# A change to a kernel

A Trainium2 kernel in raw Bass. Each change is traced through the code before it is run; then its result is given, and at the end why.

## The inputs

From the reference program:

~~~python
kernel_name = 'mk_gnn_resnorm_d1_gnn_r8_4a25e2'
_drawn_inputs = setup_inputs
def setup_inputs(seed: int=0):
    np.random.seed(seed)
    _w = jnp.asarray
    def _rec_inputs():
        import jax
        import jax.numpy as jnp
        _gk = jax.random.key(seed)
        x = -0.0005121 + 1.001 * jax.random.normal(jax.random.fold_in(_gk, 1), (12500, 64), jnp.float32)
        src = jax.random.randint(jax.random.fold_in(_gk, 2), (400000,), 0, 12500, jnp.int32)
        dst = jnp.minimum((12500 * jax.random.uniform(jax.random.fold_in(_gk, 3), (400000,)) ** 2.0).astype(jnp.int32), 99999)
        _o = jnp.argsort(dst, stable=True)
        src = src[_o]
        dst = dst[_o]
        edge_attr_64 = -8.16379e-05 + 0.999858 * jax.random.normal(jax.random.fold_in(_gk, 12), (400000, 64), jnp.float32)
        return (x, src, dst, edge_attr_64)
    x, src, dst, edge_attr_64 = _rec_inputs()
    def _L0_gnn_setup():
        import jax, jax.numpy as jnp
        import numpy as np
        N_NODES = 6250
        N_EDGES = 200000
        HID = 64
        key = jax.random.key(seed)
        ks = jax.random.split(key, 8)
        node_feat = jax.random.normal(ks[0], (N_NODES, HID), dtype=jnp.float32)
        edge_feat = jax.random.normal(ks[1], (N_EDGES, HID), dtype=jnp.float32)
        src = jax.random.randint(ks[2], (N_EDGES,), 0, N_NODES, dtype=jnp.int32)
        dst = jax.random.randint(ks[3], (N_EDGES,), 0, N_NODES, dtype=jnp.int32)
        s1 = 1.0 / np.sqrt(HID)
        s2 = 1.0 / np.sqrt(2 * HID)
        W1 = jax.random.uniform(ks[4], (HID, 2 * HID), jnp.float32, -s1, s1)
        b1 = jax.random.uniform(ks[5], (2 * HID,), jnp.float32, -s1, s1)
        W2 = jax.random.uniform(ks[6], (2 * HID, HID), jnp.float32, -s2, s2)
        b2 = jax.random.uniform(ks[7], (HID,), jnp.float32, -s2, s2)
        return {'node_feat': node_feat, 'edge_feat': edge_feat, 'src': src, 'dst': dst, 'W1': W1, 'b1': b1, 'W2': W2, 'b2': b2}
    _L0_gnn_all = _L0_gnn_setup()
    _L0_gnn_in = {k: v for k, v in _L0_gnn_all.items() if k in ('W1', 'b1', 'W2', 'b2')}
    del _L0_gnn_all
    return {'x': x, 'src': src, 'dst': dst, 'edge_attr_64': edge_attr_64, 'L0_gnn_W1': _L0_gnn_in['W1'], 'L0_gnn_b1': _L0_gnn_in['b1'], 'L0_gnn_W2': _L0_gnn_in['W2'], 'L0_gnn_b2': _L0_gnn_in['b2']}
def setup_inputs(seed=0):
    import zlib
    import numpy as np
    out = dict(_drawn_inputs(seed))
    spreads = {}
    factors = {'L0_gnn_b1': 3.143}
    for name, (base, spread) in spreads.items():
        noise = np.random.default_rng([zlib.crc32(name.encode()), seed]).standard_normal(out[name].shape)
        drawn = base * np.exp(spread * noise) if base else spread * noise
        out[name] = jnp.asarray(drawn.astype(out[name].dtype))
    for name, factor in factors.items():
        out[name] = (out[name] * factor).astype(out[name].dtype)
    return out
~~~

## The kernel

This version passes the check below. Parts that the changes do not touch are left out, as marked.

~~~python
import math
import numpy as np
from collections import namedtuple
from contextlib import ExitStack
import concourse.bass as bass
from concourse import mybir
P = 128
LN_EPS = 1e-5
PARTS = 3
TOP = 256
CROWS = 86
FINE = 16
RARE = 1e-7
Unit = namedtuple("Unit", "first width nodes block row passes")
Slot = namedtuple("Slot", "group col n width key_cols pieces")
Piece = namedtuple("Piece", "unit at cols opens closes")
def rare_above(mean, cap):
    if mean >= cap:
        return False
    term, total, k = math.exp(-mean + (cap + 1) * math.log(mean) - math.lgamma(cap + 2)), 0.0, cap + 1
    while term > 1e-30:
        total, k = total + term, k + 1
        term *= mean / k
    return total <= RARE
def plan(n_nodes, n_edges, counted, hi):
    before = lambda n: n_edges * math.sqrt(min(n, n_nodes) / n_nodes)
    spread = lambda e: math.sqrt(e * (1 - e / n_edges))
    end = 1
    while before(end) - 5.5 * spread(before(end)) < counted:
        end += 1
    def runs(n, w):
        d, t = before(n + w) - before(n), 1
        while not rare_above(d, P * t - (FINE - 1)):
            t += 1
        return t
    units, windows, n, block, row = [], [], 0, 0, 0
    while n < end:
        best = None
        for w, nodes in ((1, 5), (2, 4), (3, 3), (4, 4)):
# ... lines 40 to 43 left out
        _, w, nodes, ts = best
        if row + nodes > P:
            block, row = block + 1, 0
        units.append(Unit(n, w, nodes, block, row, tuple(ts)))
        n, row = n + nodes, row + nodes
    passes = []
# ... lines 50 to 55 left out
    while at < len(passes):
        width, n = passes[at][2], 1
        while (at + n < len(passes) and (at + n) % P and passes[at + n][2] == width and n < 10
               and (n + 1) * width * hi <= 10 * hi):
            n += 1
        pieces = []
        for k in range(n):
            u, col, _, first, last = passes[at + k]
            if not pieces or pieces[-1].unit != u:
                pieces.append(Piece(u, k, [], first, False))
            pieces[-1].cols.append(col)
            pieces[-1] = pieces[-1]._replace(closes=last)
        slots.append(Slot(at // P, at % P, n, width, width * hi, pieces))
        at += n
    groups = -(-at // P)
    ranges = []
    for g in range(groups):
        low, high = windows[g * P][0], windows[min(at, g * P + P) - 1][0]
        a = math.floor((before(low) - 5.5 * spread(before(low))) / FINE) - 1
        b = math.ceil((before(high) + 5.5 * spread(before(high))) / FINE) + 1
        ranges.append((max(0, a), min(counted // FINE, b)))
    return units, slots, windows, ranges
def narrow_chunks(n_nodes, n_edges, chunk, wide, most):
    before = lambda n: n_edges * math.sqrt(min(n, n_nodes) / n_nodes)
    count = 0
    while count < most:
        at = chunk * (count + 1)
        node = math.ceil(n_nodes * ((at + 5.5 * math.sqrt(at * (1 - at / n_edges))) / n_edges) ** 2)
        mean = before(node + wide) - before(node + 1)
        tail = mean - chunk
        if tail <= 0 or math.exp(-tail * tail / (2 * mean)) > RARE:
            break
        count += 1
    return count
def within(value, top):
    return value if isinstance(value, int) else value.with_bounds(min_val=0, max_val=top)
def timeline(units, slots, groups, gathered, counted):
    cost = [x.n * (195 + 92 * x.width) + 500 for x in slots]
    S, total = len(slots), sum(cost)
    FIRST, LAST = 90.0, 36.0 + 7.2 * gathered + 1.4 * groups
    begin, run = [], 0
    for c in cost:
        begin.append(FIRST + (LAST - FIRST) * run / total)
        run += c
    chunk = (LAST - 36.0) / gathered
    gathers_at = [[] for _ in range(S + 1)]
    s = 0
    for g in range(5 * gathered):
        while s < S and begin[s] < 36.0 + chunk * g / 5:
            s += 1
        gathers_at[s].append(divmod(g, 5))
    jobs = [(36.0 + chunk * (k + 1.4) + 6.0, "gather", k) for k in range(gathered)]
    jobs += [(70.0 + (LAST - 70.0) * (i + .5) / counted, "count", i) for i in range(counted)]
    jobs.sort()
    jobs_at = [[] for _ in range(S + 1)]
    s = 0
    for place, (t, kind, i) in enumerate(jobs):
        while s < S and begin[s] < t:
            s += 1
        jobs_at[s].append((place, kind, i))
    return gathers_at, jobs_at
def build(nc, x, src, dst, edge_attr, w1, b1, w2, b2, out):
    f32, i32, i16, bf16 = mybir.dt.float32, mybir.dt.int32, mybir.dt.int16, mybir.dt.bfloat16
    f16 = mybir.dt.float16
    ALU, ACT, AX = mybir.AluOpType, mybir.ActivationFunctionType, mybir.AxisListType
    N, D = x.shape
    E = src.shape[0]
    HID = w1.shape[1]
    TILES = 5
    CHUNK = P * TILES
    NCH = E // CHUNK
    ROWS = NCH // TILES
    ROW = TILES * CHUNK
    RT = TILES * TILES
    CCH = CROWS * TILES
    GCH = NCH - CCH
    COUNTED = CCH * CHUNK
    assert NCH * CHUNK == E and ROWS * TILES == NCH and ROWS <= P
    SHIFT = 6
    WIN = 1 << SHIFT
    NWIN = -(-N // WIN)
    SLIM = WIN // 2
    NARROW_ROWS = narrow_chunks(N, E, CHUNK, SLIM, CCH) // TILES
    width_of = lambda kind, i: SLIM if kind == "count" and i < NARROW_ROWS * TILES else WIN
    HI = -(-N // P)
    LOG_P = P.bit_length() - 1
    FH = 8
    FN = FH * P
    FB = N // FN
    FREST = HI - FB * FH
    LAST = N - (HI - 1) * P
    AGG = max(HI * P, N + WIN)
    assert FB % 2 == 0 and FREST == 2 and FREST * P <= 512
    FINES = ROW // FINE
    CFINE = CROWS * FINES
    UNITS, SLOTS, WINDOWS, RANGES = plan(N, E, COUNTED, HI)
    NU, NS, GROUPS = len(UNITS), len(SLOTS), len(RANGES)
    BLOCKS = UNITS[-1].block + 1
    assert UNITS[-1].first + UNITS[-1].nodes <= N and BLOCKS >= 4 and GROUPS <= P
    SPAN = max(b - a for a, b in RANGES)
    REC = 3 * FINE
    RUN = P // FINE
    PAD = max(0, max(RANGES[r // P][1] + RUN * j + RUN for r, (_, _, j) in enumerate(WINDOWS)) - CFINE)
    assert PAD <= 5 * P
    DENSE = [u for u, x in enumerate(UNITS) if max(x.passes) * P > TOP]
    LIST = GROUPS * P
    BLOCK_UNITS = [[u for u, x in enumerate(UNITS) if x.block == b] for b in range(BLOCKS)]
    BLOCK_ROWS = [sum(UNITS[u].nodes for u in us) for us in BLOCK_UNITS]
    BLOCK_NODE = [UNITS[us[0]].first for us in BLOCK_UNITS]
    UNIT_END = {p.unit: s for s, x in enumerate(SLOTS) for p in x.pieces if p.closes}
    BLOCK_END = [UNIT_END[us[-1]] for us in BLOCK_UNITS]
    PIECES = [(s, k) for s, x in enumerate(SLOTS) for k in range(len(x.pieces))]
    SLOT_PIECES = [sum(len(x.pieces) for x in SLOTS[:s + 1]) for s in range(NS)]
    UNIT_PIECES = {SLOTS[s].pieces[k].unit: n + 1 for n, (s, k) in enumerate(PIECES)}
    BANKS = 3
    GROUP_FIRST = [next(s for s, x in enumerate(SLOTS) if x.group == g) for g in range(GROUPS)]
    GROUP_LAST = [max(s for s, x in enumerate(SLOTS) if x.group == g) for g in range(GROUPS)]
    GATHERS_AT, JOBS_AT = timeline(UNITS, SLOTS, GROUPS, GCH, CCH)
    PLACE = {(kind, i): place for jobs in JOBS_AT for place, kind, i in jobs}
    at_slots = lambda pairs: {s: [g for t, g in pairs if t == s] for s in {t for t, _ in pairs}}
    EARLY_GROUPS = 2
    later = range(EARLY_GROUPS, GROUPS)
    SEARCH_LOAD = at_slots([(max(0, GROUP_FIRST[g] - 18), g) for g in later])
    SEARCH = at_slots([(max(0, GROUP_FIRST[g] - 11), g) for g in later])
    SUBTRACT = at_slots([(max(0, GROUP_FIRST[g] - 5), g) for g in later])
    TURN_TABLE = at_slots([(max(0, GROUP_FIRST[g] - 6), g) for g in later])
    MULTIPLY, TURN_SUMS, ADD_SUMS = {}, {}, {}
    for b in range(BLOCKS):
        s0, s1 = BLOCK_END[b] + 2, (BLOCK_END[b + 1] - 1 if b + 1 < BLOCKS else NS)
        s0, n = min(s0, NS), max(1, s1 - s0)
        for k in range(n):
            MULTIPLY.setdefault(min(s0 + k, NS), []).append((b, HI * k // n, HI * (k + 1) // n))
        TURN_SUMS.setdefault(min(s0 + n + 1, NS), []).append(b)
        ADD_SUMS.setdefault(min(s0 + n + 3, NS), []).append(b)
    XC = PARTS * D + 1
    LAG = 2
    AT_REGS = 16
    OSLOTS = 4
    RING = 3
    TABLES = 3
    GSLOTS, XSLOTS, CSLOTS = 10, 3, 6
    edge_v = edge_attr.rearrange("(c p j) f -> c p (j f)", p=P, j=TILES)
    src_v = src.rearrange("(t e) -> t e", t=ROWS)
    dst_v = dst.rearrange("(t e) -> t e", t=ROWS)
    x_v = x[0:(HI - 1) * P, :].rearrange("(h p) f -> p h f", p=P)
    src_c = src.rearrange("(c p j) -> c p j", p=P, j=TILES)
    out_v = out[0:(HI - 1) * P, :].rearrange("(h p) f -> p h f", p=P)
    record_dram = nc.dram_tensor("edge_records", (CFINE + PAD, REC), i16, kind="Internal").ap()
    most_dram = nc.dram_tensor("fine_most", (CFINE,), i16, kind="Internal").ap()
    chunk_dram = nc.dram_tensor("chunk_rows", (2, NCH), i32, kind="Internal").ap()
    with ExitStack() as ctx:
        def sb(name, shape, dt=f32):
            return ctx.enter_context(nc.sbuf_tensor(name, shape, dt))
        def sem(name):
            return ctx.enter_context(nc.semaphore(name))
        ident = sb("ident", [P, P])
        ident_h = sb("ident_h", [P, P], f16)
        iota_row = sb("iota_row", [P, WIN])
        iota_key = sb("iota_key", [P, 4 * HI], f16)
        iota_lo = sb("iota_lo", [P, P], f16)
# ... lines 216 to 221 left out
        degrees = sb("degrees", [P, BLOCKS])
        over = sb("over", [P, len(DENSE) + TILES])
        rel_t = sb("rel_t", [P, NCH * TILES], i16)
        idx_t = sb("idx_t", [P, GCH * TILES], i32)
        idx_redo = sb("idx_redo", [P, TILES], i32)
# ... lines 227 to 272 left out
        XH = HI // 2
# ... lines 274 to 285 left out
        counted_ps = ctx.enter_context(nc.psum_tensor("counted_ps", [P, 2048], f32))
# ... lines 287 to 291 left out
        chunk_ps = [ctx.enter_context(nc.psum_tensor(f"chunk_ps{k}", [P, 512], f32)) for k in range(2)]
        sums_ps = ctx.enter_context(nc.psum_tensor("sums_ps", [P, 512], f32))
        turn_ps = ctx.enter_context(nc.psum_tensor("turn_ps", [P, 512], f32))
# ... lines 295 to 319 left out
        gathered = [sem(f"gathered{s}") for s in range(XSLOTS)]
        mixed = sem("mixed")
        marked, summed, added = sem("marked"), sem("summed"), sem("added")
# ... lines 323 to 334 left out
        TURNED = {"idx": (in_chunk(src_f), [count_ps[0][:, 0:512], count_ps[0][:, 512:1024]], 4),
                  "rel": (in_chunk(rel), [count_ps[1][:, 0:512], count_ps[1][:, 512:1024]], 4)}
        def turns(name):
            _, banks, per = TURNED[name]
            for g, k in enumerate(range(0, RT, per)):
                n = min(per, RT - k)
                yield k, n, banks[g % 2][:, 0:n * ROWS].rearrange("p (k t) -> p k t", k=n)
        NTURNS = {name: len(list(turns(name))) for name in TURNED}
        ADDED = {}
# ... lines 344 to 352 left out
        ALL_ADDED = len(ADDED)
        assert ALL_ADDED == NCH + BLOCKS
        LISTS = 0
# ... lines 356 to 365 left out
        NLISTS = 2 * len(runs_of) + 2
        CONSTS = 9
        @block.sync
        def _(sp):
            sp.dma_start(src_i, src_v).then_inc(src_in, 16)
            sp.dma_start(dst_i, dst_v).then_inc(dst_in, 16)
            def load_gathered(k):
                s = k % GSLOTS
                sp.dma_start(gmsg[:, s * TILES * D:(s + 1) * TILES * D], edge_v[CCH + k]).then_inc(gin[s], 16)
            def load_counted(i):
                s = i % CSLOTS
                sp.dma_start(cmsg[:, s * TILES * D:(s + 1) * TILES * D], edge_v[i]).then_inc(cin[s], 16)
            def load_most(g):
                a, b = RANGES[g]
                if g >= 2:
                    sp.wait_ge(searched, g - 1)
                sp.dma_start(most_b[g % 2][:, 0:b - a],
                             most_dram[a:b].rearrange("(o n) -> o n", o=1).broadcast_to([P, b - a])).then_inc(most_in[g % 2], 16)
# ... lines 384 to 399 left out
            sp.wait_ge(most_made, 1)
            sp.dma_start(most_dram.rearrange("(t k) -> t k", t=CROWS), most[0:CROWS, :]).then_inc(most_out, 16)
            sp.wait_ge(records_made, 2)
            sp.dma_start(record_dram[0:CFINE, :].rearrange("(t b) k -> t (b k)", t=CROWS),
                         counts[0][0:CROWS, 0:FINES * REC].bitcast(i16)).then_inc(records_out, 16)
            sp.wait_ge(most_out, 16)
            for g in range(EARLY_GROUPS):
# ... lines 407 to 409 left out
            sp.wait_ge(x_pad, 1)
            sp.dma_start(x_all[0:LAST, (HI - 1) * D:], x[(HI - 1) * P:, :]).then_inc(x_in, 16)
            sp.wait_ge(chunk_made, 2)
            sp.dma_start(chunk_dram.rearrange("k (t s) -> t k s", t=ROWS), chunk_out[:, :, :]).then_inc(chunk_out_done, 16)
# ... lines 414 to 417 left out
            for s in range(NS + 1):
                for g in SEARCH_LOAD.get(s, []):
                    load_most(g)
                for place, kind, i in JOBS_AT[s]:
                    after = i + (GSLOTS if kind == "gather" else CSLOTS)
                    if after < (GCH if kind == "gather" else CCH):
                        sp.wait_ge(summed, place + 1)
                        if kind == "gather":
                            load_gathered(after)
# ... lines 427 to 436 left out
            def load_x(b, k):
                sp.dma_start(x_res[k], x_v[:, bass.ds(within(b * FH, (FB - 1) * FH), FH), :]).then_inc(x_res_in[k], 16)
# ... lines 439 to 441 left out
            def store(b, k):
                sp.wait_ge(out_ready, b + 1)
                sp.dma_start(out_v[:, bass.ds(within(b * FH, (FB - 1) * FH), FH), :], outb[k]).then_inc(stored[k], 16)
# ... lines 445 to 450 left out
            sp.dma_start(x_res[0][:, 0, :], x_v[:, HI - 2, :]).then_inc(x_res_in[0], 16)
            sp.dma_start(x_res[0][0:LAST, 1, :], x[(HI - 1) * P:, :]).then_inc(x_res_in[0], 16)
            store(FB - 2, 0)
            store(FB - 1, 1)
            sp.wait_ge(out_ready, FB + 1)
            sp.dma_start(out_v[:, HI - 2, :], outb[0][:, 0, :]).then_inc(stored[0], 16)
            sp.dma_start(out[(HI - 1) * P:, :], outb[0][0:LAST, 1, :]).then_inc(stored[0], 16)
            sp.wait_ge(stored[0], 16 * (FB // 2 + 2))
            sp.wait_ge(stored[1], 16 * (FB // 2))
        @block.gpsimd
        def _(pool):
# ... lines 462 to 464 left out
            nc.gpsimd.affine_select(out=ident[:, :], in_=ident[:, :], compare_op=ALU.not_equal, fill=1.0, base=0,
                                    pattern=[[-1, P]], channel_multiplier=1).then_inc(idents_made, 1)
            def iota(to, pattern, base, done):
                nc.gpsimd.iota(to, pattern=pattern, base=base, channel_multiplier=0,
                               allow_small_or_imprecise_dtypes=True).then_inc(done, 1)
# ... lines 470 to 487 left out
            nc.gpsimd.memset(degrees[:, :], 0.0).then_inc(degrees_zeroed, 1)
            nc.gpsimd.memset(over[:, len(DENSE):], 0.0).then_inc(over_zeroed, 1)
            pool.wait_ge(lists_moved, 32)
            nc.gpsimd.memset(x_all[:, (HI - 1) * D:], 0.0).then_inc(x_pad, 1)
            def gather(k, j):
                t = k % XSLOTS
                if k >= XSLOTS and j == 0:
                    pool.wait_ge(mixed, k - XSLOTS + 1)
                at, of = t * TILES + j, k * TILES + j
                pool.indirect_dma_start(xmsg[:, at * D:(at + 1) * D], None, x,
                                        bass.IndirectOffsetOnAxis(ap=idx_t[:, of:of + 1], axis=0)
                                        ).then_inc(gathered[t], 16)
            def mix(k):
                s, t = k % GSLOTS, k % XSLOTS
                pool.wait_ge(gin[s], 16 * (k // GSLOTS + 1))
                pool.wait_ge(gathered[t], 16 * TILES * (k // XSLOTS + 1))
                to = gmsg[:, s * TILES * D:(s + 1) * TILES * D]
                nc.gpsimd.tensor_tensor(to, to, xmsg[:, t * TILES * D:(t + 1) * TILES * D], ALU.add).then_inc(mixed, 1)
            def load_records(g):
                pool.wait_ge(run_ready, g + 1)
                pool.wait_ge(records_out, 32)
                if g >= 2:
                    pool.wait_ge(tables_turned, g - 1)
                pool.indirect_dma_start(records[g % 2][:, :], None, record_dram,
                                        bass.IndirectOffsetOnAxis(ap=run_at[g % 2][:, 0:1], axis=0)
                                        ).then_inc(records_in[g % 2], 16)
# ... lines 514 to 527 left out
            with pool.If(0 < redo):
                nc.gpsimd.iota(win_start, pattern=[[WIN, NWIN]], base=0, channel_multiplier=0,
                               allow_small_or_imprecise_dtypes=True).then_inc(redo_iota, 1)
                with pool.Fori(32, 32 * NCH + 1, 32) as due:
                    pool.wait_ge(consts_made, CONSTS)
                    pool.wait_ge(redo_in, due)
                    for j in range(TILES):
                        pool.indirect_dma_start(gmsg[:, j * D:(j + 1) * D], None, x,
                                                bass.IndirectOffsetOnAxis(ap=idx_redo[:, j:j + 1], axis=0),
                                                compute_op=ALU.add).then_inc(redo_gathered, 16)
            def normalize(b, k, n=FH, first=False):
                pool.wait_ge(rstd_ready, b + 1)
                if not first:
                    pool.wait_ge(stored[k], b * 8 - 8 * k)
                nc.gpsimd.tensor_tensor(outb[k][:, 0:n, :], cen[k][:, 0:n, :],
                                        rstd[k][:, 0:n].unsqueeze(2).broadcast_to([P, n, D]),
                                        ALU.mult).then_inc(out_ready, 1)
# ... lines 545 to 551 left out
        def _(act):
            act.wait_ge(src_in, 16)
            nc.scalar.copy(src_f, src_i).then_inc(src_copied, 1)
            def part(h, k):
                if k == 0:
                    act.wait_ge(x_in, 32)
                else:
                    act.wait_ge(rest[h], k)
                nc.scalar.copy(x_part(h, k),
                               x_half[h].rearrange("p (h f) -> p h f", h=XH)).then_inc(parted[h][k], 1)
            for g, (k, n, ps) in enumerate(turns("idx")):
                act.wait_ge(turned["idx"], g + 1)
                nc.scalar.copy(idx_t[:, :].rearrange("p (t k) -> p k t", k=RT)[:, k:k + n, :],
                               ps[:, :, CROWS:ROWS]).then_inc(taken["idx"], 1)
            act.wait_ge(taken["rel"], NTURNS["rel"])
            act.wait_ge(records_made, 2)
            act.wait_ge(consts_made, CONSTS)
            nc.scalar.copy(agg[:, :], zeros_b[:, 0:1].broadcast_to([D, AGG])).then_inc(agg_zeroed, 1)
            def copy_tables(g):
                act.wait_ge(tables_turned, g + 1)
                if g >= TABLES:
                    act.wait_ge(slot_made, GROUP_LAST[g - TABLES] + 1)
                nc.scalar.activation(tables[g % TABLES][:, :, :], turn_ps[:, 0:2 * P].unsqueeze(2).broadcast_to([P, 2 * P, 2]),
                                     ACT.Relu, bias=zero[:, 0:1]).then_inc(tables_copied, 1)
# ... lines 576 to 582 left out
            def keep_unit(u):
# ... lines 584 to 594 left out
                to = counts[unit.block % 2][:, :].rearrange("p (h r) -> p h r", r=P)[:, :, unit.row:unit.row + unit.nodes]
                nc.scalar.copy(to, ps.rearrange("p (n h) -> p h n", h=HI)).then_inc(unit_kept, 1)
                if u in DENSE:
                    act.wait_ge(unit_kept, u + 1)
# ... lines 599 to 601 left out
            def copy_sums(b):
                n = BLOCK_ROWS[b]
                act.wait_ge(block_summed, b + 1)
                if b >= 1:
                    act.wait_ge(sums_turned, b)
                else:
                    act.wait_ge(degrees_zeroed, 1)
                nc.scalar.copy(degrees[0:n, b:b + 1], sums_ps[0:n, XC - 1:XC])
                nc.scalar.copy(sums[0:n, 0:XC - 1], sums_ps[0:n, 0:XC - 1]).then_inc(sums_copied, 1)
# ... lines 611 to 626 left out
            def relu(b, k, n=FH, first=False):
                act.wait_ge(hid_summed, b + 1)
                if not first:
                    act.wait_ge(y_summed, b - 1)
                nc.scalar.activation(hid[k][:, 0:n * P], count_ps[k][:, 0:n * P], ACT.Relu,
                                     bias=b1_sb[:, 0:1]).then_inc(hid_ready, 1)
            def square(b, k, n=FH):
                act.wait_ge(cen_ready, b + 1)
                nc.scalar.activation(sq[k][:, 0:n, :], cen[k][:, 0:n, :], ACT.Square).then_inc(sq_ready, 1)
            def root(b, k, n=FH):
                act.wait_ge(var_ready, b + 1)
                nc.scalar.activation(std[k][:, 0:n], var[k][:, 0:n], ACT.Sqrt, bias=eps[:, 0:1],
                                     scale=1.0 / D).then_inc(std_ready, 1)
# ... lines 640 to 654 left out
        def _(dve):
            chain = [0]
            def link(ins):
                chain[0] += 1
                ins.then_inc(step, 1)
                dve.wait_ge(step, chain[0])
# ... lines 661 to 663 left out
            nc.vector.scalar_tensor_tensor(out=record_out[:, :, FINE:FINE + FINE // 2].bitcast(f16),
                                           in0=fine(hi_i[0:CROWS, :]), scalar=-float(P), in1=fine(src_i[0:CROWS, :]),
                                           op0=ALU.mult, op1=ALU.add).then_inc(records_made, 1)
            dve.wait_ge(dst_in, 16)
            nc.vector.tensor_reduce(most[:, :], fine(dst_i), axis=AX.X, op=ALU.max).then_inc(most_made, 1)
            nc.vector.scalar_tensor_tensor(out=record_out[:, :, 0:FINE], in0=fine(dst_i[0:CROWS, :]), scalar=float(HI),
                                           in1=fine(hi_i[0:CROWS, :]), op0=ALU.mult, op1=ALU.add).then_inc(records_made, 1)
            link(nc.vector.tensor_reduce(least[:, :], dst_i.rearrange("t (s e) -> t s e", s=TILES), axis=AX.X, op=ALU.min))
            nc.vector.tensor_tensor(rel.rearrange("t (s e) -> t s e", s=TILES), dst_i.rearrange("t (s e) -> t s e", s=TILES),
# ... lines 673 to 690 left out
            nc.vector.tensor_scalar(node_key[:, :], turn_ps[:, 0:GROUPS], float(HI), -1.0, ALU.mult,
                                    ALU.add).then_inc(list_kept, 1)
            nc.vector.tensor_copy(run_t[:, :], turn_ps[:, P:P + GROUPS]).then_inc(list_kept, 1)
            dve.wait_ge(list_kept, 3)
            def search(g):
                a, b = RANGES[g]
                dve.wait_ge(most_in[g % 2], 16 * (g // 2 + 1))
                nc.vector.tensor_scalar(less_b[:, 0:b - a], most_b[g % 2][:, 0:b - a], node_t[:, g:g + 1], 0.0, ALU.is_lt,
                                        ALU.add, accum_out=found[g % 2][:, 0:1]).then_inc(searched, 1)
                dve.wait_ge(searched, g + 1)
                if g >= 2:
                    dve.wait_ge(records_in[g % 2], 16 * (g // 2))
                nc.vector.scalar_tensor_tensor(out=run_at[g % 2][:, :], in0=found[g % 2][:, :], scalar=float(a),
                                               in1=run_t[:, g:g + 1], op0=ALU.add, op1=ALU.add).then_inc(run_ready, 1)
            def subtract(g):
                dve.wait_ge(records_in[g % 2], 16 * (g // 2 + 1))
                if g >= 2:
                    dve.wait_ge(tables_turned, g - 1)
                low = records[g % 2][:, :].bitcast(f16).rearrange("p (b k) -> p b k", k=REC)[:, :, 2 * FINE:REC]
                nc.vector.tensor_copy(lows[g % 2][:, :].rearrange("p (b e) -> p b e", e=FINE), low).then_inc(keys_ready, 1)
                of = records[g % 2][:, :].bitcast(f32).rearrange("p (b k) -> p b k", k=REC // 2)[:, :, 0:FINE]
                nc.vector.tensor_scalar(keys[g % 2][:, :].rearrange("p (b e) -> p b e", e=FINE), of, node_key[:, g:g + 1],
                                        float(8 * HI), ALU.subtract, ALU.min).then_inc(keys_ready, 1)
            for g in range(EARLY_GROUPS):
                search(g)
            for g, (k, n, ps) in enumerate(turns("rel")):
                dve.wait_ge(turned["rel"], g + 1)
                nc.vector.tensor_copy(rel_t[:, :].rearrange("p (t k) -> p k t", k=RT)[:, k:k + n, :],
# ... lines 719 to 725 left out
            nc.vector.tensor_copy(key_pairs, iota_key[:, :].bitcast(f32)).then_inc(iotas_set, 1)
            nc.vector.tensor_copy(lo_pairs, iota_lo[:, :].bitcast(f32)).then_inc(iotas_set, 1)
            nc.vector.tensor_copy(node_ps, iota_row[:, :]).then_inc(iotas_set, 1)
            dve.wait_ge(iotas_set, 3)
            def mark(place, kind, i):
                c = i if kind == "count" else CCH + i
                if place >= OSLOTS:
                    dve.wait_ge(summed, place - OSLOTS + 1)
                w = width_of(kind, i)
                nc.vector.tensor_tensor(
                    onehot[place % OSLOTS][:, 0:TILES * w].rearrange("p (j n) -> p j n", j=TILES),
                    node_ps[:, 0:w].unsqueeze(1).broadcast_to([P, TILES, w]),
                    rel_t[:, c * TILES:(c + 1) * TILES].unsqueeze(2).broadcast_to([P, TILES, w]),
                    ALU.is_equal).then_inc(marked, 1)
            JOB = {place: (kind, i) for jobs in JOBS_AT for place, kind, i in jobs}
            at_regs = {kind: [dve.alloc_register(f"at_{kind}{k}") for k in range(AT_REGS)] for kind in ("gather", "count")}
            def add(place):
                kind, i = JOB[place]
                if i % AT_REGS == 0:
                    c, upto = (i, CCH) if kind == "count" else (CCH + i, NCH)
                    n = min(AT_REGS, upto - c)
                    dve.load(at_regs[kind][0:n], least_row[:, c:c + n])
                at = dve.snap(at_regs[kind][i % AT_REGS], min_val=0, max_val=N - 1)
                number = ADDED["chunk", place]
                dve.wait_ge(summed, place + 1)
                if number > 1:
                    dve.wait_ge(added, number - 1)
                w = width_of(kind, i)
                to = agg[:, bass.ds(at, w)]
                nc.vector.tensor_tensor(to, to, chunk_ps[place % 2][0:D, 0:w], ALU.add).then_inc(added, 1)
            def add_sums(b):
                number, n, first = ADDED["block", b], BLOCK_ROWS[b], BLOCK_NODE[b]
                dve.wait_ge(sums_turned, b + 1)
                dve.wait_ge(added, number - 1)
                to = agg[:, first:first + n]
                nc.vector.tensor_tensor(to, to, turn_ps[0:D, 256:256 + n], ALU.add).then_inc(added, 1)
            def make_slot(s):
                slot = SLOTS[s]
                n, w = slot.n, slot.key_cols
                dve.wait_ge(tables_copied, slot.group + 1)
                if s >= RING:
                    dve.wait_ge(piece_used, SLOT_PIECES[s - RING])
                table = tables[slot.group % TABLES]
                nc.vector.tensor_tensor(
                    oh_lo[s % RING][:, 0:n * P].rearrange("p (k n o) -> p k n o", k=n, o=2),
                    lo_ps.rearrange("p (n o) -> p n o", o=2).unsqueeze(1).broadcast_to([P, n, P // 2, 2]),
                    table[:, P + slot.col:P + slot.col + n, :].unsqueeze(2).broadcast_to([P, n, P // 2, 2]), ALU.is_equal)
                nc.vector.tensor_tensor(
                    oh_key[s % RING][:, 0:n * w].rearrange("p (k n o) -> p k n o", k=n, o=2),
                    key_ps[:, 0:w].rearrange("p (n o) -> p n o", o=2).unsqueeze(1).broadcast_to([P, n, w // 2, 2]),
                    table[:, slot.col:slot.col + n, :].unsqueeze(2).broadcast_to([P, n, w // 2, 2]),
                    ALU.is_equal).then_inc(slot_made, 1)
            def take_part(h, k):
                dve.wait_ge(parted[h][k], 1)
                left = x_half[h].rearrange("p (h f) -> p h f", h=XH)
                nc.vector.tensor_tensor(left, left, x_part(h, k), ALU.subtract).then_inc(rest[h], 1)
            for s in range(NS + 1):
                for place, kind, i in JOBS_AT[s]:
                    mark(place, kind, i)
                    if place >= LAG:
                        add(place - LAG)
                if s == NS:
                    for place in range(NCH - LAG, NCH):
                        add(place)
                for g in SEARCH.get(s, []):
                    search(g)
                for g in SUBTRACT.get(s, []):
                    subtract(g)
                for b in ADD_SUMS.get(s, []):
# ... lines 795 to 803 left out
            dve.wait_ge(unit_kept, NU)
            dve.wait_ge(unit_checked, len(DENSE))
            dve.wait_ge(wide_seen, 1)
            dve.wait_ge(sums_copied, BLOCKS)
            dve.wait_ge(signs_made, 2)
            nc.vector.tensor_reduce(signs[:, 0:1], degrees[:, :], axis=AX.X, op=ALU.add).then_inc(signs_made, 1)
            nc.vector.tensor_reduce(signs[:, 1:2], over[:, :], axis=AX.X, op=ALU.max).then_inc(signs_made, 1)
            nc.vector.tensor_reduce(signs[96:97, 2:3], extra_row, axis=AX.X, op=ALU.max).then_inc(signs_made, 1)
            dve.wait_ge(signs_summed, 1)
            nc.vector.tensor_scalar(signs_row[:, 0:1], sums_ps[0:1, 256:257], float(COUNTED), None,
                                    ALU.not_equal).then_inc(redo_step, 1)
            nc.vector.tensor_reduce(signs_row[:, 1:2], sums_ps[0:1, 257:259], axis=AX.X, op=ALU.add).then_inc(redo_step, 1)
            dve.wait_ge(redo_step, 2)
            nc.vector.tensor_tensor(signs_row[:, 2:3], signs_row[:, 0:1], signs_row[:, 1:2], ALU.add).then_inc(redo_step, 1)
            dve.wait_ge(redo_step, 3)
            nc.vector.tensor_scalar(redo_i[:, :], signs_row[:, 2:3], 1.0, None, ALU.min).then_inc(redo_known, 1)
            dve.wait_ge(redo_known, 1)
            redo = dve.value_load(redo_i[0:1, 0:1], min_val=0, max_val=1)
            more = dve.alloc_register("extra_windows")
            extra_regs, least_regs = [dve.alloc_register("extra")], [dve.alloc_register("least")]
            with dve.If(0 < redo):
                dve.wait_ge(added, ALL_ADDED)
                nc.vector.memset(agg[:, :], 0.0).then_inc(redo_done, 1)
                dve.wait_ge(redo_done, 1)
                dve.wait_ge(redo_iota, 1)
                dve.reg_mov(more, 1)
                with dve.Fori(0, NCH) as c:
# ... lines 831 to 834 left out
                    with dve.Fori(0, extra + 1) as w:
                        due = dve.snap(more, min_val=1, max_val=NCH * NWIN)
                        nc.vector.scalar_tensor_tensor(
# ... lines 838 to 840 left out
                            in1=rel_t[:, bass.ds(c * TILES, TILES)].unsqueeze(2).broadcast_to([P, TILES, WIN]),
                            op0=ALU.add, op1=ALU.is_equal).then_inc(redo_marked, 1)
                        dve.wait_ge(redo_summed, due)
                        to = agg[:, bass.ds((first_at + w * WIN).with_bounds(min_val=0, max_val=N - 1), WIN)]
                        nc.vector.tensor_tensor(to, to, chunk_ps[0][0:D, 0:WIN], ALU.add).then_inc(redo_added, 1)
                        dve.wait_ge(redo_added, due)
                        dve.reg_add(more, more, 1)
                    nc.vector.memset(signs_row[:, 3:4], 0.0).then_inc(redo_done, 1)
            def center(b, k, n=FH):
                dve.wait_ge(y_summed, b + 1)
                dve.wait_ge(x_res_in[k], b * 8 + (16 - 8 * k) if n == FH else b * 8 + 32)
                y = chunk_ps[k][:, 0:n * D].rearrange("p (h f) -> p h f", h=n)
                nc.vector.tensor_tensor(res[k][:, 0:n, :], y, x_res[k][:, 0:n, :], ALU.add).then_inc(res_ready, 1)
                dve.wait_ge(res_ready, b + 1)
                nc.vector.tensor_reduce(tot[k][:, 0:n], res[k][:, 0:n, :], axis=AX.X, op=ALU.add).then_inc(tot_ready, 1)
                dve.wait_ge(tot_ready, b + 1)
                nc.vector.scalar_tensor_tensor(
                    out=cen[k][:, 0:n, :], in0=tot[k][:, 0:n].unsqueeze(2).broadcast_to([P, n, D]),
                    scalar=-1.0 / D, in1=res[k][:, 0:n, :], op0=ALU.mult, op1=ALU.add).then_inc(cen_ready, 1)
            def variance(b, k, n=FH):
                dve.wait_ge(sq_ready, b + 1)
                nc.vector.tensor_reduce(var[k][:, 0:n], sq[k][:, 0:n, :], axis=AX.X, op=ALU.add).then_inc(var_ready, 1)
            def invert(b, k, n=FH):
                dve.wait_ge(std_ready, b + 1)
                nc.vector.reciprocal(rstd[k][:, 0:n], std[k][:, 0:n]).then_inc(rstd_ready, 1)
            def recenter(b, k, n=FH):
                dve.wait_ge(out_ready, b - 1)
                center(b, k, n)
# ... lines 869 to 883 left out
        def _(pe):
            pe.wait_ge(idents_made, 2)
            def turn(name):
                flat, _, _ = TURNED[name]
                for g, (k, n, ps) in enumerate(turns(name)):
                    if g >= 2:
                        pe.wait_ge(taken[name], g - 1)
                    for i in range(n):
                        s, j = divmod(k + i, TILES)
                        tr = nc.tensor.transpose(ps[:, i, :], flat[0:ROWS, s, j, :], ident[0:ROWS, 0:ROWS])
                    tr.then_inc(turned[name], 1)
            pe.wait_ge(src_copied, 1)
            turn("idx")
            pe.wait_ge(list_read, 2)
            for k in range(2):
                tr = nc.tensor.transpose(turn_ps[:, k * P:k * P + GROUPS], list_f[k], ident[0:GROUPS, 0:GROUPS])
            tr.then_inc(list_turned, 1)
            pe.wait_ge(rel_made, 1)
            turn("rel")
            pe.wait_ge(list_kept, 3)
            def turn_table(g, added_sums=0):
                pe.wait_ge(keys_ready, 2 * g + 2)
                pe.wait_ge(idents_made, 3)
                if g:
                    pe.wait_ge(tables_copied, g)
                if added_sums:
                    pe.wait_ge(added, added_sums)
                nc.tensor.transpose(turn_ps[:, 0:P], keys[g % 2][:, :], ident[:, :])
                nc.tensor.matmul(turn_ps[:, P:2 * P], lows[g % 2][:, :], ident_h[:, :], start=True, stop=True).then_inc(tables_turned, 1)
            for g in range(EARLY_GROUPS):
                turn_table(g)
            pe.wait_ge(taken["rel"], NTURNS["rel"])
            pe.wait_ge(taken["idx"], NTURNS["idx"])
            def product(place, kind, i):
                if kind == "count":
                    s = i % CSLOTS
                    rows_at = cmsg[:, s * TILES * D:(s + 1) * TILES * D]
                    pe.wait_ge(cin[s], 16 * (i // CSLOTS + 1))
                else:
                    s = i % GSLOTS
                    rows_at = gmsg[:, s * TILES * D:(s + 1) * TILES * D]
                    pe.wait_ge(mixed, i + 1)
                if place >= 2:
                    pe.wait_ge(added, ADDED["chunk", place - 2])
                pe.wait_ge(marked, place + 1)
                w = width_of(kind, i)
                for j in range(TILES):
                    mm = nc.tensor.matmul(chunk_ps[place % 2][0:D, 0:w], rows_at[:, j * D:(j + 1) * D],
                                          onehot[place % OSLOTS][:, j * w:(j + 1) * w], start=(j == 0),
                                          stop=(j == TILES - 1))
                mm.then_inc(summed, 1)
            def count_slot(s):
                slot = SLOTS[s]
                pe.wait_ge(slot_made, s + 1)
                for piece in slot.pieces:
                    u = piece.unit
                    if piece.opens and u >= BANKS:
                        pe.wait_ge(unit_kept, u - BANKS + 1)
                        if u - BANKS in DENSE:
                            pe.wait_ge(unit_checked, DENSE.index(u - BANKS) + 1)
                    for k, col in enumerate(piece.cols):
                        n = piece.at + k
                        mm = nc.tensor.matmul(unit_ps[u % BANKS][:, col:col + slot.key_cols],
                                              oh_lo[s % RING][:, n * P:(n + 1) * P],
                                              oh_key[s % RING][:, n * slot.key_cols:(n + 1) * slot.key_cols],
                                              start=(piece.opens and k == 0), stop=False, skip_group_check=True)
                    mm.then_inc(piece_used, 1)
            def multiply(b, h0, h1):
                n = BLOCK_ROWS[b]
                if h0 == 0:
                    for h in range(2):
                        pe.wait_ge(parted[h][PARTS - 1], 1)
                    pe.wait_ge(x_ones, 1)
                    pe.wait_ge(unit_kept, BLOCK_UNITS[b][-1] + 1)
                    if b:
                        pe.wait_ge(sums_copied, b)
                for h in range(h0, h1):
                    mm = nc.tensor.matmul(sums_ps[0:n, 0:XC], counts[b % 2][:, h * P:h * P + n],
                                          x_parts[:, h * XC:(h + 1) * XC], start=(h == 0), stop=(h == HI - 1))
                if h1 == HI:
                    mm.then_inc(block_summed, 1)
            def turn_sums(b, tables_due):
                n = BLOCK_ROWS[b]
                pe.wait_ge(sums_copied, b + 1)
                pe.wait_ge(tables_copied, tables_due)
                if b:
                    pe.wait_ge(added, ADDED["block", b - 1])
                for k in range(PARTS):
                    mm = nc.tensor.matmul(turn_ps[0:D, 256:256 + n], sums[0:n, k * D:(k + 1) * D], ident[0:n, 0:n],
                                          start=(k == 0), stop=(k == PARTS - 1))
                mm.then_inc(sums_turned, 1)
            tables_due, last_turned = EARLY_GROUPS, None
            for s in range(NS + 1):
                for job in JOBS_AT[s]:
                    product(*job)
                for g in TURN_TABLE.get(s, []):
                    turn_table(g, 0 if last_turned is None else ADDED["block", last_turned])
                    tables_due = g + 1
                if s < NS:
                    count_slot(s)
                for b, h0, h1 in MULTIPLY.get(s, []):
                    multiply(b, h0, h1)
                for b in TURN_SUMS.get(s, []):
                    turn_sums(b, tables_due)
                    last_turned = b
            pe.wait_ge(weights_in, 64)
            pe.wait_ge(added, ALL_ADDED)
            pe.wait_ge(unit_kept, NU)
            pe.wait_ge(signs_made, 5)
            nc.tensor.matmul(sums_ps[0:1, 256:259], ones_f[:, :], signs[:, :], start=True, stop=True).then_inc(signs_summed, 1)
            pe.wait_ge(redo_known, 1)
            redo = pe.value_load(redo_i[0:1, 0:1], min_val=0, max_val=1)
            more = pe.alloc_register("extra_windows_pe")
            extra_reg = [pe.alloc_register("extra_pe")]
            with pe.If(0 < redo):
                pe.reg_mov(more, 1)
                with pe.Fori(0, NCH) as c:
                    pe.wait_ge(redo_gathered, c * (16 * TILES) + 16 * TILES)
                    pe.load(extra_reg, extra_row[:, bass.ds(c, 1)])
                    extra = pe.snap(extra_reg[0], min_val=0, max_val=NWIN - 1)
                    with pe.Fori(0, extra + 1) as w:
                        pe.wait_ge(redo_marked, pe.snap(more, min_val=1, max_val=NCH * NWIN))
                        for j in range(TILES):
                            mm = nc.tensor.matmul(chunk_ps[0][0:D, 0:WIN], gmsg[:, j * D:(j + 1) * D],
                                                  onehot[0][:, j * WIN:(j + 1) * WIN], start=(j == 0), stop=(j == TILES - 1))
                        mm.then_inc(redo_summed, 1)
                        pe.reg_add(more, more, 1)
                pe.wait_ge(redo_done, NCH + 1)
                nc.tensor.matmul(sums_ps[:, 0:1], ones_b[:, :], ones_b[:, 0:1], start=True, stop=True)
            def hidden(b, k, n=FH, first=False):
                if not first:
                    pe.wait_ge(hid_ready, b - 1)
                for o in range(0, n * P, 512):
                    m = min(512, n * P - o)
                    mm = nc.tensor.matmul(count_ps[k][:, o:o + m], w1_sb[:, :], agg[:, bass.ds(within(b * FN + o, AGG - m), m)],
                                          start=True, stop=True)
                mm.then_inc(hid_summed, 1)
            def project(b, k, n=FH, first=False):
                pe.wait_ge(hid_ready, b + 1)
                if not first:
                    pe.wait_ge(res_ready, b - 1)
                for part in range(PARTS):
                    nc.tensor.matmul(chunk_ps[k][:, 0:n * D], ones_b[0:1, :],
                                     b2_parts[:, part:part + 1, :].broadcast_to([1, n, D]), start=(part == 0), stop=False,
                                     skip_group_check=True)
                for i in range(n):
                    mm = nc.tensor.matmul(chunk_ps[k][:, i * D:(i + 1) * D], hid[k][:, i * P:(i + 1) * P], w2_sb[:, :],
                                          start=False, stop=(i == n - 1), skip_group_check=True)
                mm.then_inc(y_summed, 1)
            hidden(0, 0, first=True)
            hidden(1, 1, first=True)
# ... lines 1035 to 1046 left out
INPUTS = ["x", "src", "dst", "edge_attr_64", "L0_gnn_W1", "L0_gnn_b1", "L0_gnn_W2", "L0_gnn_b2"]
def kernel(**inputs):
# ... lines 1049 to 1052 left out
    for name in INPUTS:
        a = np.ascontiguousarray(inputs[name])
        arrays[f"in_{name}"] = a
        args.append(nc.dram_tensor(f"in_{name}", a.shape, mybir.dt.from_np(a.dtype), kind="ExternalInput").ap())
    shape = inputs["x"].shape
    args.append(nc.dram_tensor("out_nodes", shape, mybir.dt.float32, kind="ExternalOutput").ap())
# ... lines 1059 to 1062 left out
~~~

## The check

Each version is built for the chip and then run in the instruction-level simulator with its race detector on. The run must end, and the outputs must be finite and agree with the reference within bounds. A version can fail by a data race, a semaphore race, a deadlock, NaN or inf, wrong values, a read of memory that it has not written, or a refusal by the build. The simulator fills memory that was never written with NaN and refuses most reads of bytes that still belong to an earlier tile.

## Change 1, to the kernel above

~~~diff
--- before.py
+++ after.py
@@ -8,7 +8,7 @@
 LN_EPS = 1e-5
 PARTS = 3
 TOP = 256
-CROWS = 86
+CROWS = 90
 FINE = 16
 RARE = 1e-7
 Unit = namedtuple("Unit", "first width nodes block row passes")
@@ -109,7 +109,8 @@
     jobs.sort()
     jobs_at = [[] for _ in range(S + 1)]
     s = 0
-    for place, (t, kind, i) in enumerate(jobs):
+    for place, (_, kind, i) in enumerate(jobs):
+        t = jobs[min(place | 1, len(jobs) - 1)][0]
         while s < S and begin[s] < t:
             s += 1
         jobs_at[s].append((place, kind, i))
@@ -185,8 +186,11 @@
         s0, n = min(s0, NS), max(1, s1 - s0)
         for k in range(n):
             MULTIPLY.setdefault(min(s0 + k, NS), []).append((b, HI * k // n, HI * (k + 1) // n))
-        TURN_SUMS.setdefault(min(s0 + n + 1, NS), []).append(b)
-        ADD_SUMS.setdefault(min(s0 + n + 3, NS), []).append(b)
+        to = min(s0 + n + 2, NS)
+        while to < NS and any(t in TURN_TABLE for t in range(to, to + 4)):
+            to += 1
+        TURN_SUMS.setdefault(to, []).append(b)
+        ADD_SUMS.setdefault(min(to + 3, NS), []).append(b)
     XC = PARTS * D + 1
     LAG = 2
     AT_REGS = 16
@@ -747,12 +751,12 @@
                     dve.load(at_regs[kind][0:n], least_row[:, c:c + n])
                 at = dve.snap(at_regs[kind][i % AT_REGS], min_val=0, max_val=N - 1)
                 number = ADDED["chunk", place]
-                dve.wait_ge(summed, place + 1)
+                dve.wait_ge(summed, min(place | 1, NCH - 1) + 1)
                 if number > 1:
                     dve.wait_ge(added, number - 1)
                 w = width_of(kind, i)
                 to = agg[:, bass.ds(at, w)]
-                nc.vector.tensor_tensor(to, to, chunk_ps[place % 2][0:D, 0:w], ALU.add).then_inc(added, 1)
+                nc.vector.tensor_tensor(to, to, chunk_ps[place // 2 % 2][0:D, place % 2 * WIN:place % 2 * WIN + w], ALU.add).then_inc(added, 1)
             def add_sums(b):
                 number, n, first = ADDED["block", b], BLOCK_ROWS[b], BLOCK_NODE[b]
                 dve.wait_ge(sums_turned, b + 1)
@@ -923,12 +927,12 @@
                     s = i % GSLOTS
                     rows_at = gmsg[:, s * TILES * D:(s + 1) * TILES * D]
                     pe.wait_ge(mixed, i + 1)
-                if place >= 2:
-                    pe.wait_ge(added, ADDED["chunk", place - 2])
+                if place >= 4:
+                    pe.wait_ge(added, ADDED["chunk", place // 2 * 2 - 3])
                 pe.wait_ge(marked, place + 1)
                 w = width_of(kind, i)
                 for j in range(TILES):
-                    mm = nc.tensor.matmul(chunk_ps[place % 2][0:D, 0:w], rows_at[:, j * D:(j + 1) * D],
+                    mm = nc.tensor.matmul(chunk_ps[place // 2 % 2][0:D, place % 2 * WIN:place % 2 * WIN + w], rows_at[:, j * D:(j + 1) * D],
                                           onehot[place % OSLOTS][:, j * w:(j + 1) * w], start=(j == 0),
                                           stop=(j == TILES - 1))
                 mm.then_inc(summed, 1)
@@ -976,6 +980,9 @@
             for s in range(NS + 1):
                 for job in JOBS_AT[s]:
                     product(*job)
+                for b in TURN_SUMS.get(s, []):
+                    turn_sums(b, tables_due)
+                    last_turned = b
                 for g in TURN_TABLE.get(s, []):
                     turn_table(g, 0 if last_turned is None else ADDED["block", last_turned])
                     tables_due = g + 1
@@ -983,9 +990,6 @@
                     count_slot(s)
                 for b, h0, h1 in MULTIPLY.get(s, []):
                     multiply(b, h0, h1)
-                for b in TURN_SUMS.get(s, []):
-                    turn_sums(b, tables_due)
-                    last_turned = b
             pe.wait_ge(weights_in, 64)
             pe.wait_ge(added, ALL_ADDED)
             pe.wait_ge(unit_kept, NU)
~~~

### Trace

1. Hunks in order.
 a. `CROWS` 86 to 90: counted and gathered chunk numbers, `plan`, sizes of `record_dram`, `most_dram` and `idx_t`.
 b. `timeline`: both places of a pair take the time of the odd one, which changes `JOBS_AT`.
 c. `TURN_SUMS` and `ADD_SUMS` slots: new start, and a shift away from `TURN_TABLE` slots.
 d. `add`: waits on `summed` for the whole pair and reads a 64-column half of `chunk_ps[place // 2 % 2]`.
 e. `product`: writes that half, and waits on `added` for place `place // 2 * 2 - 3`.
 f. PE slot loop: `turn_sums` moves from after `multiply` to before `turn_table`.

2. Sizes. E = 400000 and CHUNK = 640 give NCH = 625 and ROWS = 125. With `CROWS = 90`, CCH = 450, GCH = 175 and COUNTED = 288000. ROW = 3200, FINES = 200 and CFINE = 18000, which equals COUNTED // FINE, so the caps in `RANGES` still match `record_dram`. `idx_t` falls from 3900 to 3500 bytes per partition, and `degrees` grows by about five floats. `signs[96:97]` and `extra_row` use partition 96, above row 89. Rows 0:90 start at partition 0. The bodies of `plan` are partly left out, so exact unit counts cannot be formed. The printed lines show no overflow.

3. Job pairing. `t = jobs[min(place | 1, len(jobs) - 1)][0]`: places 0 and 1 use the time of 1, places 2 and 3 that of 3, and place 624 uses min(625, 624) = 624. The times stay nondecreasing, so slots stay monotone and a pair shares a slot. An even job only moves later, so its mix and load are due no earlier than before.

4. Do the halves of `chunk_ps` hold two live sums safely? Places 0 and 1 use bank 0 at columns 0 and 64, 2 and 3 use bank 1, and 4 and 5 use bank 0 again. The odd group's `start` clears the bank's written bits, not its data (the Trainium skill's PSUM page), and the even group has already had its last matmul issued, with nothing further to accumulate. The even half therefore survives. Width 32 or 64 stays inside its half.

5. Can DVE read a bank while PE writes it? `add(0)` waits `summed >= 2`, so both products of bank 0 are complete. Product 4 waits for `added` at `ADDED["chunk", 1]`. For place 300 the wait is on place 297, the last of pair 296/297, which used bank 0, as 300 // 2 % 2 = 0 does. For 624 it is 621, with both in bank 0. `add(624)` waits for min(625, 624) + 1 = 625. No bank overlap is found.

6. Can the pair wait block DVE against PE? DVE at place p runs `mark(p)`, then `add(p - 2)`. For p = 4, `add(2)` needs `summed >= 4`, hence product 3, whose mark came at p = 3. Products 2 and 3 need no prior add. For p = 10, product 9 needs the add of place 5, done at p = 7. The one-hot ring: `mark(4)` waits `summed >= 1`, already reachable. This closes on `place >= LAG` together with the `//2*2 - 3` index.

7. `turn_table(g)` sits at PE slot GROUP_FIRST - 6, but `subtract(g)` is at DVE slot GROUP_FIRST - 5, after that slot's adds. With two jobs in the slot, the adds need only products of earlier slots, which PE issued before. A slot with four jobs, two pairs, would need `add(p - 2)` from the same slot, whose product lies behind the waiting `turn_table`. Whether pairing yields such a slot depends on slot counts that need lines of `plan` left out. This remains possible, not shown.

8. `TURN_SUMS` in middle blocks. `multiply` ends at slot s0 + n - 1 and `turn_sums` is now at s0 + n + 2 or later, before `count_slot`. That is the old point just after `count_slot(s0 + n + 1)`. The while loop leaves slots `to` to `to + 3` free of `TURN_TABLE`, so a later `turn_table`, which waits for `ADDED["block", last_turned]`, comes at `to + 4` or after, while `add_sums` is at `to + 3`. Middle blocks keep multiply, copy, turn, add.

9. Last block, b = BLOCKS - 1. `BLOCK_END[b]` is `UNIT_END` of the last unit. Units are consumed in order (`count_slot` waits for `unit_kept, u - BANKS + 1`), so the final slot NS - 1 closes the last unit. Then s0 = NS + 1, s1 = NS, and `s0, n = min(s0, NS), max(1, s1 - s0)`. The right side uses the old s0: n = max(1, -1) = 1, and s0 = NS. `MULTIPLY.setdefault(min(s0 + k, NS), [])` puts (b, 0, HI) at slot NS. `to = min(NS + 1 + 2, NS)` = NS, and the while loop does not run, so `TURN_SUMS[NS]` holds b too.

10. What does PE issue in iteration s = NS? First the products, then `for b in TURN_SUMS.get(s, []): turn_sums(b, tables_due)`, then the tables, and last `for b, h0, h1 in MULTIPLY.get(s, []): multiply(b, h0, h1)`. `turn_sums(BLOCKS - 1)` begins with `pe.wait_ge(sums_copied, b + 1)`, a wait for BLOCKS.
 `sums_copied` rises by one in `copy_sums(b)`, and that waits `act.wait_ge(block_summed, b + 1)`. `block_summed` reaches BLOCKS only from `if h1 == HI: mm.then_inc(block_summed, 1)` in `multiply(BLOCKS - 1, 0, HI)`. That call stands behind the blocked wait in PE's own stream.

11. Is there an escape? Block BLOCKS - 2 has s1 = BLOCK_END[last] - 1 = NS - 2, so its multiply ends at NS - 3 and its `turn_sums` also lands at NS, first in the list. It passes and takes `sums_turned` to BLOCKS - 1. Its copy counts only up to BLOCKS - 1 in `sums_copied`. The old loop ran `multiply` before `turn_sums` in slot NS, which met the wait. The left-out ACT lines decide when `copy_sums` is called, but the printed wait within it holds ACT at any place. DVE then stands at `dve.wait_ge(sums_turned, b + 1)` in `add_sums`, and SP stands at its waits for outputs.

12. Weighing. The chunk bank change closes on the pair waits. The four-job slot of step 7 is only possible, and it too would be a hang. The cycle in slot NS is certain on every schedule: PE waits for a copy, the copy for a matmul that PE has not reached. The forecast is a deadlock near the end of the slot loop.

Verdict before the run: it deadlocks (chance of passing: 4 in 100).

### Result

The version deadlocked.

~~~text
DeadlockException: Deadlock detected!
simulate(): machine quiescent with 5 timeline(s) still parked — deadlock:
  Core 0: PE waits for ACT, ACT waits for PE.
  The program has branches, so an instruction said to be still to come may never run.
  Core 0: PE is stuck at I-38599 (EventSemaphore, just before kernel.py:976): sums_copied (Sem156) is 51 and must be >= 52. ACT I-8946 (TensorCopy, kernel.py:614) would add 1, but comes 2 instructions after I-8944, where ACT is stuck.
  Core 0: ACT is stuck at I-8944 (EventSemaphore, just before kernel.py:613): block_summed (Sem155) is 51 and must be >= 52. PE I-38705 (Matmult, kernel.py:965) would add 1, but comes 103 instructions after I-38599, where PE is stuck.
  Core 0: PL is stuck at I-5087 (TensorLoad, kernel.py:531): redo_known (Sem184) is 0 and must be >= 1. DVE I-20338 (TensorScalarPtr, kernel.py:823) would add 1, but comes 10 instructions after I-20322, where DVE is stuck.
  Core 0: DVE is stuck at I-20322 (EventSemaphore, just before kernel.py:765): sums_turned (Sem157) is 51 and must be >= 52. PE I-38602 (Matmult, kernel.py:976) would add 1, but comes 3 instructions after I-38599, where PE is stuck.
  Core 0: SP is stuck at I-1384 (TensorLoad, kernel.py:434): redo_known (Sem184) is 0 and must be >= 1. DVE I-20338 (TensorScalarPtr, kernel.py:823) would add 1, but comes 10 instructions after I-20322, where DVE is stuck.
~~~

## Trying a fix

Step 10 already found this fault. PE's wait is `sums_copied` at 51 with 52 needed, so BLOCKS is 52; ACT's is `block_summed` at 51, whose next increment stands 103 instructions behind PE's wait. Only slot NS needs `multiply` before `turn_sums`; earlier slots can keep the new order.

~~~diff
--- before.py
+++ after.py
@@ -981,5 +981,5 @@
                 for job in JOBS_AT[s]:
                     product(*job)
-                for b in TURN_SUMS.get(s, []):
+                for b in (TURN_SUMS.get(s, []) if s < NS else []):
                     turn_sums(b, tables_due)
                     last_turned = b
@@ -991,4 +991,6 @@
                 for b, h0, h1 in MULTIPLY.get(s, []):
                     multiply(b, h0, h1)
+            for b in TURN_SUMS.get(NS, []):
+                turn_sums(b, tables_due)
             pe.wait_ge(weights_in, 64)
             pe.wait_ge(added, ALL_ADDED)
~~~

The last `multiply` now precedes its `turn_sums`, so `block_summed` can reach 52 and release ACT, PE and DVE in turn. It needs `sums_copied` at 51, which the failing run reached. Blocks listed at NS still turn in order, and no table turn lies there. The remaining risk is a race or wrong value in the tail, which the first run never reached; the chunk sums and row counts trace cleanly, so passing is likely. Chance of passing: 87 in 100.

The patched version passed the check.

The run confirms the repair in the simulator; the patched version was not run on a chip. It cures the fault: in slot NS the last `multiply` is again issued before its `turn_sums`. Earlier slots keep the moved order. It gives up a little: `turn_sums(50)`, also in slot NS, now follows `multiply(51)`, though only block 51 needed that. The pairing hunks and `CROWS = 90` passed together; none was tested alone.

## Why change 1 failed

The rule comes from the code: an engine's stream cannot wait for something that its own later instruction must start. The kernel before the change also put both calls of the last block in slot NS, and was protected because its `MULTIPLY` loop stood ahead of its `TURN_SUMS` loop there. On a chip the same semaphore cycle would hang (not run); the code settles this.

The trace in hindsight. The forecast was right. Steps 9 and 10 decided it.

Step 11 is false in "SP stands at its waits for outputs": SP is stuck earlier, at a TensorLoad needing `redo_known` >= 1. Step 8 is inexact in "That is the old point": the products of slot s0 + n + 2 now come in between.

Step 7's doubt is settled for this build: PE passed every `turn_table` before the stop, and the patched version keeps the pairing and did not hang. Step 2's "about five floats" was an estimate, and steps 2, 7 and 9 lean on left-out lines of `plan`.

To carry over. When a consumer loop is moved ahead of its producer loop within one engine's slot iteration, check the last slot, where `min(..., NS)` can put both for the same block in one iteration.
